# A change to a kernel

A Trainium2 kernel in raw Bass. Each change is traced through the code before it is run; then its result is given, and at the end why.

## The inputs

From the reference program:

~~~python
kernel_name = 'mk_seq_postln_d1_jaxref_r8_49c361'
_drawn_inputs = setup_inputs
def setup_inputs(seed: int=0):
    np.random.seed(seed)
    _w = jnp.asarray
    def _L0_attn_setup():
        import jax, jax.numpy as jnp
        import numpy as np
        N_HEAD = 16
        N_EMBED = 256
        N_BLOCK = 256
        THETA = 10000.0
        def _rope_cos_sin(n_head, head_dim):
            freqs = THETA ** (-(jnp.arange(0, head_dim, 2, dtype=jnp.float32) / head_dim))
            t = jnp.arange(n_head, dtype=jnp.float32)
            ang = jnp.outer(t, freqs)
            return (jnp.cos(ang)[None, :, None, :], jnp.sin(ang)[None, :, None, :])
        def _apply_rope(x, cos, sin):
            B, H, T, hd = x.shape
            xp = x.reshape(B, H, T, hd // 2, 2)
            a, b = (xp[..., 0], xp[..., 1])
            out = jnp.stack([a * cos - b * sin, a * sin + b * cos], axis=-1)
            return out.reshape(B, H, T, hd)
        key = jax.random.key(seed)
        ks = jax.random.split(key, 5)
        E = N_EMBED
        x = jax.random.normal(ks[0], (2, 256, E), dtype=jnp.float32)
        s = 1.0 / np.sqrt(E)
        w_attn = jax.random.normal(ks[1], (E, 3 * E), dtype=jnp.float32) * s
        b_attn = jnp.zeros((3 * E,), dtype=jnp.float32)
        w_proj = jax.random.normal(ks[2], (E, E), dtype=jnp.float32) * s
        b_proj = jnp.zeros((E,), dtype=jnp.float32)
        return {'x': x, 'w_attn': w_attn, 'b_attn': b_attn, 'w_proj': w_proj, 'b_proj': b_proj}
    _L0_attn_in = _L0_attn_setup()
    def _L0_ffn_setup():
        import jax, jax.numpy as jnp
        import numpy as np
        D_MODEL = 256
        FFN = 512
        N_EXPERTS = 8
        TOP_K = 2
        key = jax.random.key(seed)
        k1, k2, k3, k4 = jax.random.split(key, 4)
        scale = 0.02
        hidden_states = jax.random.normal(k1, (4, 128, D_MODEL), dtype=jnp.float32)
        router_w = jax.random.normal(k2, (N_EXPERTS, D_MODEL), dtype=jnp.float32) * scale
        ws = jax.random.normal(k3, (N_EXPERTS, 2 * FFN, D_MODEL), dtype=jnp.float32) * scale
        w2s = jax.random.normal(k4, (N_EXPERTS, D_MODEL, FFN), dtype=jnp.float32) * scale
        return {'hidden_states': hidden_states, 'router_w': router_w, 'ws': ws, 'w2s': w2s}
    _L0_ffn_in = _L0_ffn_setup()
    _d = {'L0_attn_x': _L0_attn_in['x'], 'L0_attn_w_attn': _L0_attn_in['w_attn'], 'L0_attn_b_attn': _L0_attn_in['b_attn'], 'L0_attn_w_proj': _L0_attn_in['w_proj'], 'L0_attn_b_proj': _L0_attn_in['b_proj'], 'L0_ffn_router_w': _L0_ffn_in['router_w'], 'L0_ffn_ws': _L0_ffn_in['ws'], 'L0_ffn_w2s': _L0_ffn_in['w2s']}
    _x0 = _d['L0_attn_x']
    _d['L0_attn_x'] = jax.random.normal(jax.random.fold_in(jax.random.key(seed), 1), (4, 512, 256), dtype=_x0.dtype)
    del _x0
    return _d
def setup_inputs(seed=0):
    import zlib
    import numpy as np
    out = dict(_drawn_inputs(seed))
    spreads = {'L0_attn_b_attn': (0.0, 0.751), 'L0_attn_b_proj': (0.0, 0.1)}
    factors = {'L0_ffn_router_w': 3.812, 'L0_ffn_ws': 3.319, 'L0_ffn_w2s': 3.322}
    for name, (base, spread) in spreads.items():
        noise = np.random.default_rng([zlib.crc32(name.encode()), seed]).standard_normal(out[name].shape)
        drawn = base * np.exp(spread * noise) if base else spread * noise
        out[name] = jnp.asarray(drawn.astype(out[name].dtype))
    for name, factor in factors.items():
        out[name] = (out[name] * factor).astype(out[name].dtype)
    return out
~~~

## The kernel

This version passes the check below. Parts that the changes do not touch are left out, as marked.

~~~python
import concourse.bass as bass
from concourse import mybir
from contextlib import ExitStack
import numpy as np
F32 = mybir.dt.float32
BF16 = mybir.dt.bfloat16
F16 = mybir.dt.float16
I32 = mybir.dt.int32
U32 = mybir.dt.uint32
ALU = mybir.AluOpType
ACT = mybir.ActivationFunctionType
AX = mybir.AxisListType
P = 128
B, T, E = 4, 512, 256
H, HD = 16, 16
NTOK = B * T
NTT = NTOK // P
TT = T // P
KC = E // P
NG = 4
GH = H // NG
NU = B * NG
PARTS = 3
QPART = [0, 0, 0, 1, 1, 2]
KPART = [0, 1, 2, 0, 1, 0]
SK = HD * len(QPART)
SKM = SK + PARTS * GH
# ... lines 28 to 32 left out
NEARLY = ((B - 1) * T * TOPK - NX * (P - 1) + P - 1) // P
NLATE = NTILES - NEARLY
NPOOL = 8
NSLOT = NX * REGION + NTAB * P
# ... lines 37 to 40 left out
UNIT = FF
NUNIT = KC * NX * 2
SPARE = 2 * UNIT
NSG, NTG = 10, 5
class Tally:
    def __init__(self):
        self.n = 0
    def step(self):
        self.n += 1
        return self.n
def block_kernel(nc, x, xT, w_attn, b_attn, w_proj, b_proj, router_wT, w1T, w2T, cos_sin, cf, cb, kones, tokid, unused, out):
    ctx = ExitStack()
    with ctx:
# ... lines 54 to 70 left out
        CB = sb("CB", [P, 8 * P], BF16)
        identb, maskT, tri, onesb = (CB[:, n * P:(n + 1) * P] for n in range(4))
# ... lines 73 to 89 left out
        TAB = sb("TAB", [1, 2, NTAB], I32)
        K = [sb(f"K{g}", [P, GH, T], BF16) for g in range(NG)]
        Q = [sb(f"Q{g}", [P, GH, T], BF16) for g in range(NG)]
        VA = [sb(f"VA{p}", [P, TT, GH, 2 * HD]) for p in range(2)]
        O = sb("O", [P, T])
        PT = [sb(f"PT{n}", [P, 2 * T]) for n in range(NTG)]
# ... lines 96 to 100 left out
        XB = sb("XB", [P, TT, E])
# ... lines 102 to 121 left out
        SLI = sb("SLI", [P, TT, TOPK], I32)
        PAIRF = sb("PAIR", [P, TT, TOPK, 2])
        PAIR = PAIRF[:, :, :, :].rearrange("p n k o -> p (n k o)").bitcast(I32).rearrange("p (n k o) -> p n k o", n=TT, k=TOPK)
        WA = W1[:, 0:2304].rearrange("p (k f) -> p k f", k=3)
        WR = W1[:, 2304:3840].rearrange("p (k f) -> p k f", k=3)
        RT = W1[:, 3840:4096].rearrange("p (k f) -> p k f", k=2)
        RTMP = W1[:, 4096:5120].rearrange("p (k f) -> p k f", k=4)
        XTB = [W1[:, 5120 + 1024 * n:6144 + 1024 * n].rearrange("p (k t) -> p k t", k=KC) for n in range(B)]
        QF = [W1[:, 9216 + 512 * n:9728 + 512 * n] for n in range(4)]
        R1 = [W1[:, 11264 + 512 * n:11776 + 512 * n] for n in range(4)]
        PB = [W1[:, 13312 + 768 * n:14080 + 768 * n].bitcast(BF16).rearrange("p (r t) -> p r t", r=3) for n in range(4)]
        BC = sb("BC", [P, 4])
        ONE = sb("ONE", [P, 1])
        EX0 = sb("EX0", [P, 1])
        XG = [PT[0][:, 256 * n:256 * n + 256].bitcast(F16) for n in range(3)]
        XGT = [PT[1][:, 256 * n:256 * n + 256].bitcast(F16).rearrange("p (r k t) -> p r k t", r=2, k=KC) for n in range(3)]
        SIL, HH = PT[2][:, 0:512], PT[2][:, 512:1024]
        HT = PT[3][:, 0:512].rearrange("p (k t) -> p k t", k=4)
        YS = [PT[4][:, 256 * n:256 * n + 256] for n in range(3)]
        IDXA = sb("IDXA", [P, NTILES, 2], I32)
        NF = sb("NF", [P, NX])
        GE = sb("GE", [P, NX, 16])
        NT = sb("NT", [P, NX])
        CT = sb("CT", [P, NX])
        FT = sb("FT", [P, NX])
        TAKEN = sb("TAKEN", [P, NX])
        STEPS = sb("STEPS", [P, NX])
        LEFT = sb("LEFT", [P, NX])
        G8 = sb("G8", [P, NX, NX])
        GJ, GP = (XT1[0:1, :, :, :].rearrange("p n k t -> p (n k t)")[:, n * NTAB * NX:(n + 1) * NTAB * NX].rearrange("p (j e) -> p j e", e=NX) for n in range(2))
        EJ = sb("EJ", [1, NTAB])
        PJ = sb("PJ", [1, NTAB])
        RJ = sb("RJ", [1, NTAB])
        PS = ctx.enter_context(nc.psum_tensor("PS", [P, 8, 512], F32))
        bank = [PS[:, n, :] for n in range(8)]
        Sb = [bank[0], bank[1]]
        STb = [PS[:, 2 + 2 * n:4 + 2 * n, :] for n in range(2)]
        Ob = bank[6]
        MISC = bank[7]
        Ot = MISC.rearrange("p (i h d) -> p i h d", i=TT, h=GH)
        maxb = Ob.bitcast(BF16)
        s_zero, s_wv, s_bqk, s_bv = sem("s_zero"), sem("s_wv"), sem("s_bqk"), sem("s_bv")
        s_wqk = [sem(f"s_wqk{k}") for k in range(KC)]
        s_const, s_rope, s_x = sem("s_const"), sem("s_rope"), [sem(f"s_x{b}") for b in range(B)]
        s_sync = {n: sem("a_" + n) for n in ("init", "one", "dve", "wr", "bias", "bc", "ps", "vps", "qf", "h", "r", "m", "l", "v", "rb")}
        a = s_sync
# ... lines 168 to 174 stand in the diff
        s_xb, s_x1w, s_w, s_sc = sem("s_xb"), sem("s_x1w"), sem("s_w"), sem("s_sc")
        f = {n: sem("c_" + n) for n in ("xt", "xgt", "g", "u", "sil", "h", "th", "ht", "yp", "ys")}
        s_idx, s_g = ([sem(f"s_{n}{q}") for q in range(TRIO)] for n in ("idx", "xg"))
        s_acc = sem("s_acc")
        G, U, XP, HP, YP = bank[0], bank[1], bank[2], bank[3], bank[4]
        XPh = XP.bitcast(F16)
        def nth(j):
            return 16 * (j // TRIO + 1)
        block = ctx.enter_context(nc.Block())
        V_AFTER = ((0, 1), (2, 3), (4, 5), (6, 7))
        def rope_views(k):
            pairs = [src[:, k, 0:2 * E].rearrange("p (q f two) -> p two q f", two=2, q=2) for src in (WA, WR)]
            return [[pair[:, n, :, :] for n in range(2)] for pair in pairs] + [[RT[:, n, :].unsqueeze(1).broadcast_to([P, 2, P]) for n in range(2)]]
        @block.sync
        def _(sp):
            def load_x(b):
                sp.dma_start(XTB[b], xT[:, b * T:(b + 1) * T].rearrange("(k p) t -> p k t", p=P)).then_inc(s_x[b], 16)
            sp.dma_start(RT, cos_sin.partition_broadcast(P)).then_inc(s_rope, 16)
            for k in range(KC):
                sp.dma_start(WA[:, k, 0:2 * E], w_attn[k * P:(k + 1) * P, 0:2 * E]).then_inc(s_wqk[k], 16)
            sp.dma_start(WA[0:1, 2, 0:2 * E], b_attn[0:2 * E].unsqueeze(0)).then_inc(s_bqk, 16)
            load_x(0)
            sp.dma_start(WA[:, 0:2, 2 * E:3 * E], w_attn[:, 2 * E:3 * E].rearrange("(k p) f -> p k f", p=P)).then_inc(s_wv, 16)
            sp.dma_start(WA[:, 2, 2 * E:3 * E], b_attn[2 * E:3 * E].partition_broadcast(P)).then_inc(s_bv, 16)
            for b in range(1, B):
                load_x(b)
            sp.wait_ge(a["init"], 1)
            sp.dma_start(x1_dram[NTOK:NTOK + P, :], AO[:, 0, :].bitcast(F16)).then_inc(s_zero, 16)
            sp.dma_start(acc_dram[NTOK:NTOK + P, :], AO[:, 0, :]).then_inc(s_zero, 16)
        @block.gpsimd
        def _(pool):
            pool.dma_start(tok_dram, unused).then_inc(s_sc, 16)
            pool.wait_ge(s_sc, 16)
        @block.scalar
        def _(act):
            act.wait_ge(s_wqk[KC - 1], 16)
            act.dma_start(CF[:, :], cf).then_inc(s_const, 16)
            act.dma_start(CB[:, :], cb).then_inc(s_const, 16)
            for g in range(NG):
                act.dma_start(K[g][SK:SKM, :, :], kones).then_inc(s_const, 16)
            act.dma_start(WP[:, :, :], w_proj.rearrange("c p f -> p c f")).then_inc(s_const, 16)
            act.dma_start(RW[:, :, :], router_wT.rearrange("(k p) e -> p k e", p=P)).then_inc(s_const, 16)
            act.dma_start(BP[:, :], b_proj.partition_broadcast(P)).then_inc(s_const, 16)
            act.dma_start(TOK[:, :], tokid).then_inc(s_const, 16)
            def middle_part(b, c):
                act.wait_ge(a["r"], 4 * b + c + 1)
# ... lines 221 to 236 left out
        def _(dve):
            t = Tally()
            def link(ins):
                ins.then_inc(a["dve"], 1)
                dve.wait_ge(a["dve"], t.step())
# ... lines 242 to 246 left out
            dve.memset(SQ[:, :], 0.0).then_inc(s["sq"], 1)
# ... lines 248 to 357 left out
        def live(b, k, lag):
            if not isinstance(b, int):
                return True
            return 0 <= b * NG + k - lag < NU
# ... lines 362 to 368 left out
        def slot_of(k, n):
            return (k * NTG + n) % 2
        @block.sync
        def _(sp):
            def load_unit(b, g):
                u = b * NG + g
                after(early(b, g, NG), (sp, s["ST"], (u - NG) * NTG + NTG))
                for which, dst, parts in ((1, K[g], KPART), (0, Q[g], QPART)):
                    for r, part in enumerate(parts):
                        src = qk_dram[which, part, g * GH * HD:(g + 1) * GH * HD, bass.ds(b * T, T)]
                        sp.dma_start(dst[r * HD:(r + 1) * HD, :, :], src.rearrange("(h d) t -> d h t", d=HD)).then_inc(s_kq[g], 16)
            def load_w1(n):
                at = n * 4 * UNIT
                sp.dma_start(W1[:, SPARE + at:SPARE + at + 4 * UNIT], w1T[:, at:at + 4 * UNIT]).then_inc(s_w1, 16)
            for b in range(B):
                for c in range(4):
                    sp.wait_ge(a["l"], 4 * b + c + 1)
                    sp.dma_start(qk_dram[c // 2, :, (c % 2) * P:(c % 2 + 1) * P, b * T:(b + 1) * T].rearrange("r p t -> p r t"),
                                 PB[c]).then_inc(s_pb[c], 16)
                if b == 0:
                    for c in range(4):
                        sp.wait_ge(s_pb[c], 16)
                load_unit(0, b)
            for c in range(4):
                sp.wait_ge(s_pb[c], 16 * B)
            sp.dma_start(XB[:, :, :], x[0:T, :].rearrange("(n p) f -> p n f", p=P)).then_inc(s_xb, 16)
            sp.wait_ge(a["v"], 8)
            for n in range(4):
                load_w1(n)
            for g in range(NG):
                load_unit(1, g)
                if g == 0:
                    sp.wait_ge(s_w1, 4 * 16)
                load_w1(4 + g)
            for b in range(2, B):
                for g in range(NG):
                    load_unit(b, g)
                    if g % 2 == 0:
                        at = ((b - 2) * 2 + g // 2) * (NX * E)
                        sp.dma_start(W2[:, bass.ds(at, NX * E)], w2T[:, bass.ds(at, NX * E)]).then_inc(s_w, 16)
        @block.gpsimd
        def _(pool):
            t = Tally()
            def link(ins):
                ins.then_inc(s["pool"], 1)
                settle(pool, s["pool"], t.step())
            def fill_v(b, k):
                v, g = b * NG + k - 1, (k - 1) % NG
                row = b if k else b - 1
                after(early(b, k, 3), (pool, s["pv"], (v - 2) * 3 + 3))
                for j in range(TT):
# ... lines 420 to 425 stand in the diff
                m = MX[p][:, :, :].rearrange("p h i -> p i h")
                part = [NP[p][:, :, r * GH:(r + 1) * GH] for r in range(PARTS)]
                link(pool.tensor_scalar(NM[:, 0, :, :], m, -1.0, None, ALU.mult))
                link(pool.tensor_copy(part[0], NM[:, 0, :, :]))
                link(pool.tensor_tensor(NM[:, 1, :, :], NM[:, 0, :, :], part[0], ALU.subtract))
                link(pool.tensor_copy(part[1], NM[:, 1, :, :]))
                pool.tensor_tensor(part[2], NM[:, 1, :, :], part[1], ALU.subtract).then_inc(s["np"], 1)
                settle(pool, s["np"], u + 1)
            def inverse_std(b, h):
                two = slice(2 * h, 2 * h + 2)
                settle(pool, s["var"], b * 2 + h + 1)
                link(pool.tensor_scalar(VE[:, two, :], MV[:, two, 1:2], EPS, None, ALU.add))
                pool.tensor_tensor(RS[:, two, :], VE[:, two, :], MHALF[:, :].unsqueeze(1).broadcast_to([P, 2, 1]), ALU.pow).then_inc(s["rs"], 1)
            def residual(b):
                after(early(b, 0, 1), (pool, s_x1w, b * 32))
                settle(pool, s_xb, b * 16 + 16)
                pool.tensor_tensor(XB[:, :, :], XB[:, :, :], BP[:, :].unsqueeze(1).broadcast_to([P, TT, E]), ALU.add).then_inc(s["xb"], 1)
            def pairs(r):
                settle(pool, s_sc, r * (16 * TT * TOPK) + 16)
                link(pool.tensor_copy(PAIR[:, :, :, 0], TOK[:, bass.ds(r * TT, TT)].unsqueeze(2).broadcast_to([P, TT, TOPK])))
                settle(pool, s["slots"], r + 1)
                settle(pool, s["wts"], r + 1)
            def scatter(r, part):
                if part == 0:
                    pairs(r)
                for n in range(2 * part, 2 * part + 2):
                    scatter_rows(n)
            def scatter_rows(n):
                for k in range(TOPK):
                    pool.indirect_dma_start(tok_dram, bass.IndirectOffsetOnAxis(ap=SLI[:, n, k:k + 1], axis=0),
                                            PAIR[:, n, k, :], None).then_inc(s_sc, 16)
            def scales():
                pool.wait_ge(s["f2"], 1)
                pool.tensor_tensor(ROOT[0][:, :], F2[1][:, :], MHALF[:, :], ALU.pow)
                pool.tensor_tensor(ROOT[1][:, :], F2[1][:, :], HALF[:, :], ALU.pow).then_inc(s["root"], 1)
                pool.wait_ge(s["root"], 1)
                pool.tensor_scalar(SW[:, :], ROOT[0][:, :], WSCALE, None, ALU.mult).then_inc(s["sc"], 1)
                pool.tensor_scalar(CW[:, :], ROOT[1][:, :], 1.0 / (WSCALE * XSCALE), None, ALU.mult).then_inc(s["sc"], 1)
                pool.wait_ge(s["sc"], 2)
            def weights_low(u):
                pool.wait_ge(s["hi"], u + 1)
                link(pool.tensor_scalar(WLO[:, :], W1[:, SPARE + u * UNIT:SPARE + (u + 1) * UNIT], SW[:, :], None, ALU.mult))
                pool.tensor_tensor(w1h[:, (2 * u + 1) * UNIT:(2 * u + 2) * UNIT], WLO[:, :], w1h[:, 2 * u * UNIT:(2 * u + 1) * UNIT],
                                   ALU.subtract).then_inc(s["lop"], 1)
                pool.wait_ge(s["lop"], u + 1)
            pool.wait_ge(s_const, 10 * 16)
            pool.wait_ge(a["v"], 8)
# ... lines 473 to 482 stand in the diff
                    scatter(b - 2, 1)
                if not early(b, k, NG) and k == 1:
                    residual(b - 1)
            for k in range(NG):
                step(0, k, False, False)
            for k in range(NG):
                step(1, k, routing=False)
            for b in range(2, B):
                for k in range(NG):
                    if (b, k) == (B - 1, 0):
                        scales()
                    step(b, k)
                    if b == B - 1:
                        for u in range(2 * k, 2 * k + 2):
                            weights_low(u)
# ... lines 498 to 503 stand in the diff
                pool.wait_ge(s_idx[q], nth(j))
                if j >= TRIO:
                    pool.wait_ge(f["xt"], j - TRIO + 1)
                rows = x1_dram[0:(B - 1) * T, :] if j < NEARLY else x1_dram
                pool.indirect_dma_start(XG[q], None, rows, bass.IndirectOffsetOnAxis(ap=IDXA[:, j, 0:1], axis=0)).then_inc(s_g[q], 16)
            def add_result(j):
                pool.wait_ge(f["ys"], j + 1)
                if j:
                    pool.wait_ge(s_acc, j * 16)
                pool.indirect_dma_start(acc_dram, bass.IndirectOffsetOnAxis(ap=IDXA[:, j, 0:1], axis=0), YS[j % TRIO], None,
                                        compute_op=ALU.add).then_inc(s_acc, 16)
            pool.wait_ge(s_x1w, 32 * (B - 1))
            pool.wait_ge(s_zero, 2 * 16)
            pool.wait_ge(s["pv"], 3 * NU)
            for j in range(TRIO):
                gather(j)
            for h in range(2):
                inverse_std(B - 1, h)
            for j in range(NTILES):
                if j + TRIO == NEARLY:
                    pool.wait_ge(s_x1w, 32 * B)
                if j + TRIO < NTILES:
                    gather(j + TRIO)
                if j:
                    add_result(j - 1)
                if j == 4:
                    pairs(B - 1)
                if 4 <= j < 8:
                    scatter_rows(j - 4)
            add_result(NTILES - 1)
        @block.scalar
        def _(act):
            def exps(b, k, n):
                v = b * NG + k - 2
                act.wait_ge(s["ST"], v * NTG + n + 1)
                after(early(b, k, 3), (act, s["pv"], (v - 1) * 3 + (1, 1, 2, 2, 3)[n]))
                act.activation(PT[n][:, :], STb[slot_of(k, n)].rearrange("p a n -> p (a n)"), ACT.Exp).then_inc(s["exp"], 1)
            def outputs(b, k):
                act.wait_ge(s["pv"], (b * NG + k - 3) * 3 + 3)
                act.activation(O[:, :], Ob, ACT.Copy).then_inc(s["ocp"], 1)
            def ao_columns(b, h, src):
                act.wait_ge(s["at"], b * 2 + h + 1)
                act.activation(XT1[:, 2 * h:2 * h + 2, :, :].rearrange("p n k t -> p (n k t)"), src, ACT.Copy).then_inc(s["atc"], 1)
            def x1_columns(b, h, src):
                act.wait_ge(s["tp"], b * 2 + h + 1)
                act.activation(XT1[:, 2 * h:2 * h + 2, :, :].rearrange("p n k t -> p (n k t)"), src, ACT.Copy).then_inc(s["xt"], 1)
            def gate_exp(b):
                act.wait_ge(s["dl"], b + 1)
                act.activation(EX[:, :], DL[:, :], ACT.Exp).then_inc(s["ex"], 1)
            def max_rows(b, k):
                u, g = b * NG + k, (k - 1) % NG
                act.wait_ge(s["mt"], u)
                act.activation(Q[g][SK:SKM, :, :], maxb[SK:SKM, 0:T].unsqueeze(1).broadcast_to([PARTS * GH, GH, T]),
                               ACT.Copy).then_inc(s["qm"], 1)
            def squares(b, i):
# ... lines 559 to 561 left out
                settle(act, s["sq"], c + 1)
                act.activation(W1[:, 0:SPARE], W1[:, bass.ds(SPARE + c * 2 * UNIT, 2 * UNIT)], ACT.Square,
                               accum_out=SQ[:, bass.ds(c, 1)]).then_inc(s["sq"], 1)
            def weights_high(units):
                for u in range(*units):
                    if u == 0:
                        act.wait_ge(s["sc"], 2)
                    if 2 <= u <= NPOOL + 1:
                        act.wait_ge(s["lop"], u - 1)
                    elif u >= 2:
                        act.wait_ge(s["lo"], u - 1 - NPOOL)
                    act.activation(w1h[:, 2 * u * UNIT:(2 * u + 1) * UNIT], W1[:, SPARE + u * UNIT:SPARE + (u + 1) * UNIT], ACT.Copy,
                                   scale=SW[:, :]).then_inc(s["hi"], 1)
            def x1_high(b):
                act.wait_ge(s["x1"], b * 2 + 2)
                act.activation(X1S[:, :, 0, :], X1[:, :, :], ACT.Copy, scale=XSCALE).then_inc(s["xh"], 1)
            def store_x1(b):
                act.wait_ge(s["xl"], b + 1)
                act.dma_start(x1_dram[bass.ds(b * T, T), :].rearrange("(n p) f -> p n f", p=P), X1S[:, :, :, :].rearrange("p n r f -> p n (r f)")).then_inc(s_x1w, 16)
                act.dma_start(acc_dram[bass.ds(b * T, T), :].rearrange("(n p) f -> p n f", p=P), X1[:, :, :]).then_inc(s_x1w, 16)
            def step(b, k, tails=True, routing=True):
                for n in range(NSG):
                    if n in ST_AT and live(b, k, 2):
                        exps(b, k, ST_AT[n])
                    if n == 1 and live(b, k, 3):
                        outputs(b, k)
                    if n == MAXT_AT and live(b, k, 1):
                        max_rows(b, k)
                    if routing and (k, n) == (END_GATE_AT if last_steps(b) else GATE_AT):
                        gate_exp(b - 2)
                    if b in (1, 2) and n in SQUARES_AT:
                        squares(b, 2 * k + SQUARES_AT[n])
                    if b == B - 1 and (k, n) in POOL_SPLIT_AT:
                        weights_high((POOL_SPLIT_AT[k, n], POOL_SPLIT_AT[k, n] + 1))
                    if last_steps(b) and (k, n) in SPLIT_AT:
                        weights_high((SPLIT_AT[k, n], SPLIT_AT[k, n] + 1))
                    if tails and (k, n) in AT_AT:
                        ao_columns(b - 1, AT_AT[k, n], MISC)
                    if tails and (k, n) in XT_AT:
                        x1_columns(b - 1, XT_AT[k, n], MISC)
                    if tails and (k, n) == X1_HIGH_AT:
                        x1_high(b - 1)
                if tails and k == 3:
                    store_x1(b - 1)
                    act.dma_start(XB[:, :, :], x[bass.ds(b * T, T), :].rearrange("(n p) f -> p n f", p=P)).then_inc(s_xb, 16)
            act.wait_ge(s_const, 10 * 16)
            for k in range(NG):
                step(0, k, False, False)
            for k in range(NG):
                step(1, k, routing=False)
            for b in range(2, B):
                for k in range(NG):
                    step(b, k)
            for k in range(3):
                step(B, k, tails=False)
# ... lines 617 to 634 left out
            for j in range(NTILES):
# ... lines 636 to 644 left out
                elif j == 1:
                    store_x1(B - 1)
                elif j == 2:
# ... lines 648 to 650 left out
        def _(dve):
            t = Tally()
            def link(ins):
                ins.then_inc(s["dve"], 1)
                settle(dve, s["dve"], t.step())
            def reduces(b, k, n):
# ... lines 657 to 660 left out
                for h, i, at in granule(n):
                    w = (i + 1) * P
                    src = Sb[n % 2][:, at:at + w]
                    last = dve.tensor_tensor_reduce(src, src, maskS[:, TT * P - w:], 1.0, LOW, ALU.add, ALU.max, MX[p][:, h, i:i + 1])
                last.then_inc(s["Sf"], 1)
            def normalise(b, k):
# ... lines 667 to 670 left out
                if k == 3 and not early(b, k, NG):
                    dve.wait_ge(s["at"], b * 2)
                dve.tensor_tensor(AO[:, :, g * GH * HD:(g + 1) * GH * HD].rearrange("p i (h d) -> p i h d", d=HD), Ot[:, :, :, 0:HD],
                                  RC[:, :, :, :].broadcast_to([P, TT, GH, HD]), ALU.mult).then_inc(s["nrm"], 1)
            def post(b, h, src):
# ... lines 676 to 686 left out
                last.then_inc(s["var"], 1)
            def normal_rows(b, h):
                dve.wait_ge(s["rs"], b * 2 + h + 1)
# ... lines 690 to 692 left out
            def mark(ins):
                ins.then_inc(s["dve"], 1)
                return t.step()
            done = {}
            def route(r, part):
# ... lines 698 to 700 left out
                elif part == 1:
# ... lines 702 to 705 left out
                elif part == 2:
# ... lines 707 to 710 left out
                elif part == 3:
# ... lines 712 to 714 left out
                elif part == 4:
# ... lines 716 to 720 left out
                elif part == 5:
                    settle(dve, s["dve"], done["hot"])
                    dve.tensor_tensor(MC[:, :, :], OH[0][:, :, :], OH[1][:, :, :], ALU.add).then_inc(s["mc"], 1)
                elif part == 6:
# ... lines 725 to 727 left out
                elif part == 7:
# ... lines 729 to 734 left out
                elif part == 8:
# ... lines 736 to 742 left out
                elif part == 9:
# ... lines 744 to 746 left out
                    dve.tensor_tensor(PAIRF[:, :, 1, 1], PAIRF[:, :, 0, 1], EX[:, :], ALU.mult).then_inc(s["wts"], 1)
                    done["count"] = mark(dve.tensor_reduce(MSUM[:, :], MC[:, :, :].rearrange("p n e -> p e n"), AX.X, ALU.add))
                elif part == 10:
                    settle(dve, s["dve"], done["count"])
                    dve.tensor_tensor(MRUN[:, :], MRUN[:, :], MSUM[:, :], ALU.add).then_inc(s["mrun"], 1)
            def weights_low(units):
                for u in range(*units):
                    dve.wait_ge(s["hi"], u + 1)
                    dve.scalar_tensor_tensor(w1h[:, (2 * u + 1) * UNIT:(2 * u + 2) * UNIT], W1[:, SPARE + u * UNIT:SPARE + (u + 1) * UNIT], SW[:, :],
                                             w1h[:, 2 * u * UNIT:(2 * u + 1) * UNIT], ALU.mult, ALU.subtract).then_inc(s["lo"], 1)
            def early_table():
                dve.wait_ge(s["cnt"], 1)
                link(dve.tensor_copy(NF[:, :], bank[0][:, 0:NX]))
                link(dve.tensor_tensor(GE[:, :, 1:16], NF[:, :].unsqueeze(2).broadcast_to([P, NX, 15]),
                                       thr16[:, 1:16].unsqueeze(1).broadcast_to([P, NX, 15]), ALU.is_ge))
# ... lines 762 to 780 left out
            def entries(first, count):
                link(dve.scalar_tensor_tensor(RJ[:, 0:count], EJ[:, 0:count], float(REGION), PJ[:, 0:count], ALU.mult, ALU.add))
                link(dve.tensor_copy(TAB[:, 0, first:first + count], RJ[:, 0:count]))
                dve.tensor_scalar(TAB[:, 1, first:first + count], EJ[:, 0:count], float(NX - 1), None, ALU.min).then_inc(s["tab"], 1)
            def late_table(part):
                if part == 0:
                    dve.wait_ge(s["cnt"], 2)
# ... lines 788 to 791 left out
                elif part == 1:
# ... lines 793 to 797 left out
                elif part == 2:
                    places(NEARLY, NLATE)
                elif part == 3:
# ... lines 801 to 803 left out
                elif part == 4:
                    link(dve.tensor_scalar(PJ[:, 0:NLATE], PJ[:, 0:NLATE], TAKEN[0:1, 0:1], float(P), ALU.add, ALU.mult))
                    entries(NEARLY, NLATE)
            def x1_low(b):
                settle(dve, s["xh"], b + 1)
                dve.scalar_tensor_tensor(X1S[:, :, 1, :], X1[:, :, :], XSCALE, X1S[:, :, 0, :], ALU.mult, ALU.subtract).then_inc(s["xl"], 1)
            def step(b, k, tails=True, routing=True):
                for n in range(NSG):
                    if live(b, k, 0):
                        reduces(b, k, n)
                    if n == OT_AT + 1 and live(b, k, 3):
                        normalise(b, k)
                    if tails and (k, n) in POST_AT:
                        post(b - 1, POST_AT[k, n], MISC)
                    if tails and (k, n) in NORM_AT:
                        normal_rows(b - 1, NORM_AT[k, n])
                    if routing and not last_steps(b) and (k, n) in ROUTE_AT:
                        route(b - 2, ROUTE_AT[k, n])
                    if last_steps(b) and (k, n) in END_ROUTE_AT:
                        for part in END_ROUTE_AT[k, n]:
                            route(b - 2, part)
                    if last_steps(b) and (k, n) == END_COUNT_AT:
                        early_table()
                    if tails and (k, n) == X1_LOW_AT:
                        x1_low(b - 1)
                    if last_steps(b) and (k, n) in SPLIT_AT:
                        weights_low((SPLIT_AT[k, n], SPLIT_AT[k, n] + 1))
# ... lines 831 to 833 left out
            for k in range(NG):
                step(0, k, False, False)
            for k in range(NG):
                step(1, k, routing=False)
            for b in range(2, B):
                for k in range(NG):
                    if (b, k) == (B - 1, 0):
                        dve.wait_ge(s["sqp"], 1)
                        link(dve.tensor_reduce(F2[0][:, :], bank[0][:, 0:KC * NX], AX.X, ALU.add))
                        dve.tensor_scalar(F2[1][:, :], F2[0][:, :], 1e-30, None, ALU.max).then_inc(s["f2"], 1)
                    step(b, k)
            for k in range(3):
                step(B, k, tails=False)
# ... lines 847 to 853 left out
            for j in range(NTILES):
                dve.wait_ge(f["sil"], j + 1)
                dve.wait_ge(f["u"], j + 1)
                if j:
                    dve.wait_ge(f["th"], j)
                dve.scalar_tensor_tensor(HH, U, CW[:, :], SIL, ALU.mult, ALU.mult).then_inc(f["h"], 1)
                dve.wait_ge(f["th"], j + 1)
                if j:
                    dve.wait_ge(f["yp"], j)
                dve.tensor_copy(HT.rearrange("p k t -> p (k t)"), HP).then_inc(f["ht"], 1)
                if j == 0:
                    x1_low(B - 1)
                elif j == 1:
                    for part in range(4):
                        route(B - 1, part)
                elif j == 2:
                    for part in range(4, 6):
                        route(B - 1, part)
                elif j == 3:
                    for part in range(6, 11):
                        route(B - 1, part)
                elif 5 <= j < 10:
                    late_table(j - 5)
        @block.tensor
        def _(pe):
            mm = nc.tensor.matmul
            def S(b, k, n):
                u, p = b * NG + k, k
                if n == 0:
                    pe.wait_ge(s_kq[k], (b + 1) * (16 * 2 * len(QPART)))
                after(early(b, k, 1) and n < 2, (pe, s["Sf"], u * NSG + n - 1))
                dst = Sb[n % 2]
                for h, i, at in granule(n):
                    w = (i + 1) * P
                    last = mm(dst[:, at:at + w], Q[p][0:SK, h, i * P:(i + 1) * P], K[p][0:SK, h, 0:w], start=True, stop=True)
                last.then_inc(s["S"], 1)
            def where(h, j):
                if j == 2:
                    return 4, h // 2, 2 * P * (h % 2)
                return (0 if j == 0 else 2) + h // 2, h % 2, (0, 0, 0, 3 * P)[j]
            def ST(b, k, n):
                v, g = b * NG + k - 2, (k - 2) % NG
                if n == 0:
                    pe.wait_ge(s["qm"], v + 1)
                after(early(b, k, 3) and n < 2, (pe, s["exp"], v * NTG + n - 1))
                for h in range(GH):
                    for j in range(TT):
                        gr, bk, at = where(h, j)
# ... lines 902 to 913 stand in the diff
                        pe.wait_ge(s["qm"], v + 2)
                    else:
                        pe.wait_ge(s["ocp"], v)
                for j in ((0,), (1, 3), (2,))[n]:
                    for h in range(GH):
                        gr, bk, at = where(h, j)
                        last = mm(Ob[32 * h:32 * h + 32, j * P:T], VA[p][:, j, h, :], PT[gr][:, bk * T + at:bk * T + at + T - j * P],
                                  start=(j == 0), stop=(j == 2), tile_position=(0, 32 * h))
                last.then_inc(s["pv"], 1)
            def maxT(b, k):
                u, p = b * NG + k, (k - 1) % 2
                after(early(b, k, 3), (pe, s["ocp"], u - 2))
                pe.wait_ge(s["np"], u)
                for i in range(TT):
                    last = nc.tensor.transpose(maxb[SK:SKM, i * P:(i + 1) * P], NP[p][:, i, :], identb, tile_position=(0, SK))
                last.then_inc(s["mt"], 1)
            def outputs_T(b, k, last_reader):
                if last_reader:
                    pe.wait_ge(*last_reader)
                pe.wait_ge(s["ocp"], b * NG + k - 2)
                for i in range(TT):
                    last = nc.tensor.transpose(MISC[:, i * P:(i + 1) * P], O[:, i * P:(i + 1) * P], ident)
                last.then_inc(s["ot"], 1)
            def ao_T(b, h, last_reader, dst=MISC):
                if last_reader:
                    pe.wait_ge(*last_reader)
                for n in range(2):
                    for k in range(KC):
                        last = nc.tensor.transpose(dst[:, (n * KC + k) * P:(n * KC + k + 1) * P], AO[:, 2 * h + n, k * P:(k + 1) * P], ident)
                last.then_inc(s["at"], 1)
            def out_proj(b, h, last_reader, dst=MISC):
                pe.wait_ge(*last_reader)
                for n in range(2):
                    for k in range(KC):
                        last = mm(dst[:, n * E:(n + 1) * E], XT1[:, 2 * h + n, k, :], WP[:, k, :], start=(k == 0), stop=(k == KC - 1))
                last.then_inc(s["ap"], 1)
            def x1_T(b, h, last_reader, dst=MISC):
                if last_reader:
                    pe.wait_ge(*last_reader)
                pe.wait_ge(s["x1"], b * 2 + h + 1)
                for n in range(2):
                    for k in range(KC):
                        last = nc.tensor.transpose(dst[:, (n * KC + k) * P:(n * KC + k + 1) * P], X1[:, 2 * h + n, k * P:(k + 1) * P], ident)
                last.then_inc(s["tp"], 1)
            def logits(b, last_reader):
                if last_reader:
                    pe.wait_ge(*last_reader)
                for n in range(TT):
                    if n % 2 == 0 and not last_reader:
                        pe.wait_ge(s["xt"], b * 2 + n // 2 + 1)
                    for k in range(KC):
                        last = mm(MISC[:, n * NX:(n + 1) * NX], XT1[:, n, k, :], RW[:, k, :], start=(k == 0), stop=(k == KC - 1))
                last.then_inc(s["lgp"], 1)
            def ranks(b, last_reader):
# ... lines 968 to 970 left out
                for n in range(TT):
                    dst = MISC[:, n * NX:(n + 1) * NX]
                    mm(dst, tri, MC[:, n, :], start=True, stop=False)
                    for m in range(n):
                        mm(dst, onesb, MC[:, m, :], start=False, stop=False)
                    last = mm(dst, onesb, MRUN[:, :], start=False, stop=True)
                last.then_inc(s["rkp"], 1)
            def step(b, k, tails=True, routing=True):
                u, r = b * NG + k, b - 1
                if k == 3 and tails:
                    reader = (s["atc"], r * 2 + 2)
                elif k == 0 and routing:
                    reader = (s["xt"], r * 2)
                elif k == 1 and routing:
                    reader = (s["rk"], r)
                else:
                    reader = None if early(b, k, 4) else (s["nrm"], u - 3)
                for n in range(NSG):
                    if live(b, k, 0):
                        S(b, k, n)
                    if n in ST_AT and live(b, k, 2):
                        ST(b, k, ST_AT[n])
                    if n in PV_AT and live(b, k, 3 if n == 1 else 2):
                        PV(b, k, PV_AT[n], 3 if n == 1 else 2)
                    if routing and (k, n) == LOGITS_AT:
                        logits(b - 2, reader)
                        reader = (s["lg"], r)
                    if n == OT_AT and live(b, k, 3):
                        outputs_T(b, k, reader)
                        reader = (s["nrm"], u - 2)
                    if n == MAXT_AT and live(b, k, 1):
                        maxT(b, k)
                    if tails and (k, n) in AT_AT:
                        h = AT_AT[k, n]
                        ao_T(r, h, reader)
                        reader = (s["atc"], r * 2 + h + 1)
                    if tails and (k, n) in OUT_AT:
                        h = OUT_AT[k, n]
                        out_proj(r, h, reader)
                        reader = (s["res"], r * 2 + h + 1)
                    if tails and (k, n) in XT_AT:
                        h = XT_AT[k, n]
                        x1_T(r, h, reader)
                        reader = (s["xt"], r * 2 + h + 1)
                    if routing and (k, n) == (END_RANKS_AT if last_steps(b) else RANKS_AT):
                        ranks(b - 2, reader)
                    if last_steps(b) and (k, n) == END_COUNT_AT:
                        pe.wait_ge(s["mrun"], B)
                        pe.wait_ge(s["Sf"], NU * NSG)
                        mm(bank[0][:, 0:NX], onesb, MRUN[:, :], start=True, stop=True).then_inc(s["cnt"], 1)
# ... lines 1021 to 1023 left out
            for k in range(NG):
                step(0, k, False, False)
            for k in range(NG):
                step(1, k, routing=False)
            for b in range(2, B):
                for k in range(NG):
                    if (b, k) == (B - 1, 0):
                        pe.wait_ge(s["sq"], KC * NX + 1)
                        pe.wait_ge(s["Sf"], b * NG * NSG)
                        mm(bank[0][:, 0:KC * NX], ONESF[:, :], SQ[:, :], start=True, stop=True).then_inc(s["sqp"], 1)
                        pe.wait_ge(s["f2"], 1)
                    step(b, k)
            for k in range(3):
                step(B, k, tails=False)
# ... lines 1038 to 1051 left out
            def half(j, e, dst, n, done):
                for k in range(KC):
                    for x_part, w_part in ((0, 0), (0, 1), (1, 0)):
                        at = (e + k * NX) * (4 * UNIT) + (2 * n + w_part) * UNIT
                        last = mm(dst, XGT[j % TRIO][:, x_part, k, :], w1h[:, bass.ds(at, UNIT)], start=(k == x_part == w_part == 0), stop=(k == KC - 1 and x_part == 1))
# ... lines 1057 to 1073 left out
            def down(j, e):
# ... lines 1075 to 1077 left out
                for k in range(FF // P):
                    last = mm(YP[:, 0:E], HT[:, k, :], W2[:, bass.ds((e + k * NX) * E, E)], start=(k == 0), stop=(k == FF // P - 1))
                last.then_inc(f["yp"], 1)
            pe.wait_ge(s["tab"], 1)
            pe.wait_ge(s_w, 16 * (FF // P))
            pe.wait_ge(s["exp"], NU * NTG)
            rows_T(0)
            pe.wait_ge(s["lop"], NPOOL)
            pe.wait_ge(s["lo"], NUNIT - NPOOL)
            e_before = None
            for j in range(NTILES):
                if j == NEARLY:
                    pe.wait_ge(s["tab"], 2)
# ... lines 1091 to 1100 left out
                elif j == 1:
                    logits(r, None)
                elif j == 3:
                    ranks(r, (s["lg"], B))
                elif j == 5:
                    pe.wait_ge(s["rk"], B)
                    pe.wait_ge(s["mrun"], B + 1)
                    mm(MISC[:, 0:NX], onesb, MRUN[:, :], start=True, stop=True).then_inc(s["cnt"], 1)
# ... lines 1109 to 1112 left out
        def _(sp):
            def fetch(j):
                if j >= TRIO:
                    sp.wait_ge(s_idx[j % TRIO], nth(j) - 16)
                at = sp.value_load(TAB[0:1, 0, j:j + 1], min_val=0, max_val=NSLOT - P)
                sp.dma_start(IDXA[:, j, :], tok_dram[bass.ds(at, P), :]).then_inc(s_idx[j % TRIO], 16)
            sp.wait_ge(s["tab"], 1)
# ... lines 1120 to 1122 left out
            sp.wait_ge(s["tab"], 2)
# ... lines 1124 to 1126 left out
        d = {n: sem("d_" + n) for n in ("stat", "var", "ve", "rs", "nm", "out")}
# ... lines 1128 to 1130 left out
        YB = [PT[c // 2][:, c % 2 * CTILES * E:(c % 2 + 1) * CTILES * E].rearrange("p (n f) -> p n f", n=CTILES) for c in range(NCHUNK)]
        END = K[0][:, :, :].rearrange("p h t -> p (h t)").bitcast(F32)
# ... lines 1133 to 1147 left out
        def _(pool):
            for c in range(NCHUNK):
                row = slice(c * CTILES, (c + 1) * CTILES)
                pool.wait_ge(d["ve"], c + 1)
                pool.tensor_tensor(RSA[:, row, :], VEA[:, row, :], MHALF[:, :].unsqueeze(1).broadcast_to([P, CTILES, 1]), ALU.pow).then_inc(d["rs"], 1)
        @block.vector
        def _(dve):
            def statistics(c):
# ... lines 1156 to 1162 left out
                last.then_inc(d["var"], 1)
                dve.wait_ge(d["var"], c + 1)
                row = slice(c * CTILES, (c + 1) * CTILES)
                dve.tensor_scalar(VEA[:, row, :], MVA[:, row, 1:2], EPS, None, ALU.add).then_inc(d["ve"], 1)
            def shift(c):
                row = slice(c * CTILES, (c + 1) * CTILES)
                dve.wait_ge(d["rs"], c + 1)
# ... lines 1170 to 1183 left out
def constants():
# ... lines 1185 to 1196 left out
    kones = np.zeros((PARTS * GH, GH, T), bf)
# ... lines 1198 to 1207 left out
def kernel(**inputs):
# ... lines 1209 to 1213 left out
    arrays = {
        "x": x, "xT": x.T, "w_attn": a["L0_attn_w_attn"], "b_attn": a["L0_attn_b_attn"], "w_proj": a["L0_attn_w_proj"].reshape(KC, P, E),
        "b_proj": a["L0_attn_b_proj"], "router_wT": a["L0_ffn_router_w"].T,
# ... lines 1217 to 1226 left out
    return r.results[0]["out"].reshape(B, T, E)
~~~

## The check

Each version is built for the chip and then run in the instruction-level simulator with its race detector on. The run must end, and the outputs must be finite and agree with the reference within bounds. A version can fail by a data race, a semaphore race, a deadlock, NaN or inf, wrong values, a read of memory that it has not written, or a refusal by the build. The simulator fills memory that was never written with NaN and refuses most reads of bytes that still belong to an earlier tile.

## Change 1, to the kernel above

~~~diff
--- before.py
+++ after.py
@@ -168,7 +168,7 @@
         s_pb = [sem(f"s_pb{c}") for c in range(4)]
         names = ("S", "Sf", "np", "pool", "qm", "ST", "exp", "pv", "va", "ocp", "ot", "rc", "nrm",
                  "mt", "at", "atc", "ap", "res", "x1", "xb", "tp", "xt", "lgp", "lg", "mc", "rkp", "rk", "mrun", "dve", "dl", "ex", "slots",
-                 "cnt", "var", "rs", "wts", "tab", "xh", "xl", "sq", "sqp", "f2", "root", "sc", "hi", "lo", "lop")
+                 "cnt", "var", "rs", "wts", "tab", "xh", "xl", "sq", "sqp", "f2", "root", "sc", "hi", "lo", "lop", "cut")
         s = {n: sem("b_" + n) for n in names}
         s_kq = [sem(f"s_kq{g}") for g in range(NG)]
         s_w1 = sem("s_w1")
@@ -420,6 +420,22 @@
                     last = pool.tensor_copy(VA[g % 2][:, j, :, 0:HD],
                                             VR[:, bass.ds(row * TT + j, 1), g * GH * HD:(g + 1) * GH * HD].rearrange("p o (h d) -> p (o h) d", d=HD))
                 last.then_inc(s["va"], 1)
+            def cut(b, k, n):
+                v = b * NG + k - 2
+                pool.wait_ge(s["exp"], v * NTG + n + 1)
+                if n < 2:
+                    blocks = PT[n][:, :].rearrange("p (b c) -> p b c", b=2)[:, :, 0:P]
+                    steps = [[0, 2], [1, P]]
+                elif n < 4:
+                    blocks = PT[n][:, :].rearrange("p (b c) -> p b c", b=2)
+                    for at in (0, 3 * P):
+                        last = pool.affine_select(blocks[:, :, at:at + P], blocks[:, :, at:at + P], [[0, 2], [1, P]], ALU.is_ge, 0.0, base=0, channel_multiplier=-1)
+                    last.then_inc(s["cut"], 1)
+                    return
+                else:
+                    blocks = PT[n][:, :].rearrange("p (b c) -> p b c", b=4)[:, :, 0:P]
+                    steps = [[0, 4], [1, P]]
+                pool.affine_select(blocks, blocks, steps, ALU.is_ge, 0.0, base=0, channel_multiplier=-1).then_inc(s["cut"], 1)
             def maxima(b, g):
                 u, p = b * NG + g, g % 2
                 settle(pool, s["Sf"], (u + 1) * NSG)
@@ -473,10 +489,15 @@
             def step(b, k, tails=True, routing=True):
                 if live(b, k, 1):
                     fill_v(b, k)
+                if live(b, k, 2):
+                    for n in range(NTG - 1):
+                        cut(b, k, n)
                 if tails and k >= 2:
                     inverse_std(b - 1, k - 2)
                 if routing and k == 1:
                     scatter(b - 2, 0)
+                if live(b, k, 2):
+                    cut(b, k, NTG - 1)
                 if live(b, k, 0):
                     maxima(b, k)
                 if routing and k == 1:
@@ -498,6 +519,7 @@
             step(B, 0, False, False)
             for part in range(2):
                 scatter(B - 2, part)
+            step(B, 1, False, False)
             residual(B - 1)
             def gather(j):
                 q = j % TRIO
@@ -902,12 +924,11 @@
                         if gr != n:
                             continue
                         dst = STb[slot_of(k, n)][:, bk, :]
-                        mm(dst[:, at:at + T - j * P], K[g][0:SKM, h, j * P:(j + 1) * P], Q[g][0:SKM, h, j * P:T], start=True, stop=False)
-                        last = mm(dst[:, at:at + P], identb, maskT, start=False, stop=True)
+                        last = mm(dst[:, at:at + T - j * P], K[g][0:SKM, h, j * P:(j + 1) * P], Q[g][0:SKM, h, j * P:T], start=True, stop=True)
                 last.then_inc(s["ST"], 1)
             def PV(b, k, n, lag=2):
                 v, p = b * NG + k - lag, (k - lag) % 2
-                pe.wait_ge(s["exp"], v * NTG + (2, 4, 5)[n])
+                pe.wait_ge(s["cut"], v * NTG + (2, 4, 5)[n])
                 if n == 0:
                     pe.wait_ge(s["va"], v + 1)
                     if live(b, k, 1):
~~~

### Trace

1. The hunks, in order.
   - Hunk 1 adds the semaphore name "cut".
   - Hunk 2 adds a GpSimd function `cut(b, k, n)`, an in-place `affine_select` on `PT[n]`. It waits on `s["exp"]` and increments `s["cut"]`.
   - Hunk 3 calls `cut` for n = 0..3 after `fill_v`, and for n = 4 before `maxima`.
   - Hunk 4 adds `step(B, 1, False, False)` after the scatter of B-2 and before `residual(B - 1)`.
   - Hunk 5 removes the `identb`/`maskT` matmul in `ST` (banks 2 to 5) and sets `stop=True`. `PV` now waits on `s["cut"]` instead of `s["exp"]`.

2. Names and operands. The printed semaphores come to about 110 with "cut", against the 256 on the core, of which some are reserved. `PT[n]` lies in SBUF, so GpSimd may touch it. Views: n < 2 gives [128, 2, 128] with steps `[[0, 2], [1, P]]`; n = 4 gives [128, 4, 128] with `[[0, 4], [1, P]]`; n = 2, 3 give two slices [128, 2, 128]. Every shape matches its pattern.

3. Are the right columns cut? `where(h, 0)` gives group h//2, bank h%2, at 0: the diagonal block is columns 0:128 of each 512 block. j = 1 gives groups 2 and 3 at 0, and j = 3 the same groups at 384. The code cuts at 0 and 3*P. j = 2 gives group 4, bank h//2, at 0 or 256, so four blocks of 256 are cut at 0:128. All sixteen diagonal blocks are covered.

4. The direction. In ST the partition is the key and the column the query. The affine value is column minus partition, kept where >= 0, else 0.0. Causality needs query >= key, the same triangle that the mask's name `maskT` implies. The denominator comes from the same PT through VA, so numerator and sum agree.

5. Can the unmasked exponential overflow before the select? Row maxima come from the causally masked S, so a future key can exceed the maximum. Weights are scaled by 1/16 and the bias spread is 0.751, so an entry of q or k has a variance near 1.56. Over 16 dimensions even an unscaled score has a spread near 6. An excess of 88 is out of reach. The select also replaces rather than multiplies.

6. PSUM groups. Each ST region is now one matmul with `start=True, stop=True`. In a bank with j = 1 and j = 3, the second start clears bits, not data, as the Trainium skill's PSUM page states. Nothing accumulates there later, so the first region stays.

7. Counts. cut for v = 0 runs at (0, 2), reaching 5; a middle v = 7 runs at (2, 1), 36..40; v = 15 runs at (B, 1), 76..80. `step(B, 0)` covers v = 14. For n = 2, 3 only the second select increments. Could the first be unfinished? The two selects touch disjoint columns, and the skill's GPSIMD page has each core go to N+1 only after its share of N, with completion needing all eight. The increment therefore covers both.

8. RAW on PT: ACT increments "exp", `cut` waits `v * NTG + n + 1`, and PE waits `v * NTG + (2, 4, 5)[n]` on "cut". PV part 0 reads groups 0, 1; part 1 reads 2, 3; part 2 reads 4. Each is covered. WAR: the next `exps` waits "pv" `(v - 1) * 3 + (1, 1, 2, 2, 3)[n]`, and that PV waited for the cut. Later aliases (XG in PT[0], YS in PT[4]) follow `pool.wait_ge(s["pv"], 3 * NU)` or PE's order.

9. Which waits went with the replaced line? ST still waits on "exp" itself, `v * NTG + n - 1`, before reusing a double bank, so removing the PV wait on "exp" opens no bank.

10. Deadlock in steady state. PV part 0 of step u waits for cuts of step u, so the pool must be past `maxima` of step u-1. Through `qm >= v + 2` PE already waited for maxT(u), which waits `np >= u`. No new cycle there. At k = 1 the pool then runs `scatter(b - 2, 1)` and `residual(b - 1)`. Residual needs `s_xb >= b * 16`, whose load was issued at the end of step (b-1, 3), and an older store. Both are past.

11. `inverse_std` now sits behind cuts 0..3. Can `normal_rows` block DVE while cut 3 needs a later S? DVE stopped at slot n0 has released Sf through n0, so PE can still run to S at n0+2. Group 3 must be issued by then. ST_AT, NORM_AT and XT_AT are left out, so this cannot be closed in full. Cut 4, the latest exponential, is placed after `inverse_std`, which keeps the longest wait off this chain.

12. Cut 4 at k = 1 sits behind `scatter(b - 2, 0)`, which waits "slots" and "wts". PE needs cut 4 only at n = 1 of the next step. Its reader at k = 1 is `(s["rk"], r)`, so ranks(b-2) must lie in k = 0 steps. The values thus come from DVE after that, most likely within k = 0 or 1; ROUTE_AT is left out.

13. The tail. Cuts of v = 15 wait behind `scatter(B - 2, ...)`. Does its data need PV of v = 15? In (B, 1) PE's `outputs_T` waits rk >= 3, so END_RANKS_AT must be in (B, 0). Cut 4 of v = 14 precedes the scatter, so normalise in (B, 0) and PV part 2 at (B, 1) are fed. Only if route part 9 stood in DVE order behind something needing unit 15, such as normalise of (B, 2), would a cycle close. END_ROUTE_AT and SPLIT_AT are left out. DVE has no reduces in these steps, and END_COUNT_AT also needs part 10 done, which favours early slots.

14. The pool's `weights_low` at B-1 now precedes the next step's cuts. It waits "hi" from ACT at POOL_SPLIT_AT, left out. If units 2k and 2k+1 lie in step k, ACT reaches them without the later cuts.

15. Moved `residual(B - 1)`: its inputs are ready from step (B-1, 3). The visible `step(B, k, tails=False)` calls do not call `post` for B-1, so its reader comes later.

16. Weighing. Values, shapes, counts and hazards close on printed lines. What remains is a possible wait cycle through the hidden schedule tables, most of all at the tail. The riskiest new access is the in-place select on PT, closed by `pe.wait_ge(s["cut"], v * NTG + (2, 4, 5)[n])` together with the "pv" wait in `exps`. The forecast is a pass, with deadlock as the main alternative.

Verdict before the run: it passes the check (chance of passing: 72 in 100).

### Result

The version failed with a data race.

~~~text
RaceCondition: Single-core race (core 0)
READ(XB) without proper synchronization with prior op WRITE(XB) which is Pool instruction #325, but this READ is only synchronized with Pool instructions through #319.
Prior Instruction I-1306 :  PL TensorTensor wait:S[s_xb]>=64 out=[dt.float32@XB_set:[[1024, 128], [1, 1024]]] in=[dt.float32@XB_set:[[1024, 128], [1, 1024]], dt.float32@BP_set:[[256, 128], [0, 4], [1, 256]]] op=AluOpType.add  update:S[b_xb]++1
Current Instruction I-1309 :  PL TensorTensor wait:S[s_xb]>=64 out=[dt.float32@XB_set:[[1024, 128], [1, 1024]]] in=[dt.float32@XB_set:[[1024, 128], [1, 1024]], dt.float32@BP_set:[[256, 128], [0, 4], [1, 256]]] op=AluOpType.add  update:S[b_xb]++1
~~~

## Trying a fix

Both instructions in the message are the Pool add of BP into XB from `residual`, and both wait for `s_xb` at 64, which is `b * 16 + 16` for b = 3. So `residual(B - 1)` runs twice. The added `step(B, 1, False, False)` ends in `if not early(b, k, NG) and k == 1:`, which calls `residual(b - 1)`; the explicit `residual(B - 1)` that follows repeats it. I-1309 reads XB, which I-1306 (Pool #325) wrote, while its synchronization with Pool reaches only #319. A wait between them would leave the bias added twice and one count too many on `s["xb"]`. The repair must leave one call. Dropping the explicit one keeps the cuts of unit 15 and the call already inside `step`. The other tail call, `step(B, 0, False, False)`, has k = 0 and adds no residual.

~~~diff
--- before.py
+++ after.py
@@ -521,5 +521,4 @@
                 scatter(B - 2, part)
             step(B, 1, False, False)
-            residual(B - 1)
             def gather(j):
                 q = j % TRIO
~~~

One add per batch remains, so `s["xb"]` totals 4 again and BP enters once. The kept call stands after the last `cut` and the scatter, where the first of the two stood. The last call of `live(b, k, 2)` has v = 15, so the cut total stays 80. What may still show is a hidden deadlock or wrong values later in the tail, but the run already issued both adds after those cuts, which makes a wait cycle there unlikely. Chance of passing: 88 in 100.

The patched version passed the check.

The pass confirms that the repeated add was the fault and that the remaining cuts and waits hold together; the patched version was not run on a chip. The patch cures the fault: the extra call is gone, no order is added and nothing of the change is given up. The forecast's total of 4 for `s["xb"]` rests in part on `early`, whose definition is left out. No other printed place repeats the slip.

## Why change 1 failed

The check wants a wait or an explicit drain between a Pool write and a later Pool read of the same bytes; the message shows the missing order. The second call's `s_xb` and `s_x1w` thresholds were already met, so they ordered nothing after the first add. Before the change, the explicit call was the only residual of the tail.

A chip would most likely give wrong values: a consumer would see the bias added once only if it finished reading between the adds (not run). The ordering alone is less clear. Both adds start at partition 0, so each core rereads its own partitions, and the hazard that the Trainium skill's GPSIMD page states is between different cores.

The trace in hindsight. Step 15 went wrong. It calls the line "Moved `residual(B - 1)`" and checks only that its inputs are ready and its reader comes later. The line did not move: the diff shows it as context below an added call. Step 10 had itself written that at k = 1 the pool runs `residual(b - 1)`, yet the new call was not run by hand with b = B and k = 1.

Step 7 followed the same call for its cut counts, 76 to 80, and those are right, but it listed nothing else that the call issues.

The tail deadlock feared in step 13 and kept in step 16 is not a fault: the patched version's run ended with the same cuts in place. Step 16's claim that values and hazards close on printed lines was false for `XB`.

To carry over. When a change adds one more call of a shared step function with flags off, list every branch that those arguments still enter, and compare them with the explicit calls next to it for work done twice.
